# A change to a kernel

A Trainium2 kernel in Tile for eight cores. Each change is traced through the code before it is run; then its result is given, and at the end why.

## The inputs

From the reference program:

~~~python
kernel_name = 'mk_adj_ffn_d1_adj_r2_8495fe'
~~~

The reference program's inputs, by name, type and shape, before any split over the cores:

~~~text
x: bfloat16 [128, 128, 128]
adj: bfloat16 [128, 128, 128]
L0_gnn_Wq: bfloat16 [128, 128]
L0_gnn_bq: bfloat16 [128]
L0_gnn_Wk: bfloat16 [128, 128]
L0_gnn_bk: bfloat16 [128]
L0_gnn_Wv: bfloat16 [128, 128]
L0_gnn_bv: bfloat16 [128]
L0_gnn_Wo: bfloat16 [128, 128]
L0_gnn_bo: bfloat16 [128]
L0_ffn_Wr: bfloat16 [128, 8]
L0_ffn_W1s: bfloat16 [128, 512]
L0_ffn_b1s: bfloat16 [512]
L0_ffn_W2s: bfloat16 [512, 128]
L0_ffn_b2s: bfloat16 [128]
L0_ffn_W1p: bfloat16 [8, 128, 512]
L0_ffn_b1p: bfloat16 [8, 512]
L0_ffn_W2p: bfloat16 [8, 512, 128]
L0_ffn_b2p: bfloat16 [8, 128]
~~~

## The kernel

This version passes the check below.

~~~python
from concourse import mybir
import contextlib
import concourse.bass as bass
from concourse.libnrt import PhysicalAddress
from concourse.kernels.custom_comms.operand import get_peer_info
F32 = mybir.dt.float32
BF16 = mybir.dt.bfloat16
I32 = mybir.dt.int32
U32 = mybir.dt.uint32
ALU = mybir.AluOpType
ACTF = mybir.ActivationFunctionType
AX = mybir.AxisListType
NEG = -9000000000000000.0
NG = 16
GRP = 4
NGRP = NG // GRP
SPG = 2
CAP = SPG * GRP * 128
NB = (2 * CAP + 8 * 127) // 128
NBP = (NB + 1) // 2
W = GRP * 128
def input_shard_spec():
    ax = ("core_a", "core_b", "hbm")
    return {"x": (ax, None, None), "adj": (ax, None, None)}
def bc(ap, shape):
    return ap.to_broadcast(shape)
def kernel(tc, ins, outs):
    nc = tc.nc
    out = outs[0]
    x, adj = ins["x"], ins["adj"]
    V, S, P, T, SY = nc.vector, nc.scalar, nc.gpsimd, nc.tensor, nc.sync
    with tc.sbuf_pool(name="const", bufs=1) as cp, tc.sbuf_pool(name="work", bufs=2) as wp, tc.psum_pool(
        name="ps", bufs=1
    ) as pp, tc.tile_pool(name="dram", bufs=1, space=bass.MemoryType.DRAM) as dp, tc.manual_schedule(
        engines={mybir.EngineType.Activation, mybir.EngineType.PE, mybir.EngineType.DVE, mybir.EngineType.Pool}
    ):
        def big(shape, name):
            return pp.tile(shape, F32, name=name, tag="S", bufs=3)
        def small(shape, name, dt=F32):
            return pp.tile(shape, dt, name=name, tag="M", bufs=2)
        xa = [cp.tile([128, GRP, 128], BF16, name=f"xa{g}") for g in range(NGRP)]
        xr = [cp.tile([128, GRP, 128], BF16, name=f"xr{g}") for g in range(NGRP)]
        ad = [cp.tile([128, GRP, 128], BF16, name=f"ad{g}") for g in range(NGRP)]
        wqkv = cp.tile([128, 3, 128], BF16, name="wqkv")
        wo = cp.tile([128, 128], BF16, name="wo")
        brow = cp.tile([128, 128], BF16, name="brow")
        bcol = cp.tile([128, 3], BF16, name="bcol")
        wr = cp.tile([128, 8], BF16, name="wr")
        w1 = cp.tile([128, 9, 512], BF16, name="w1")
        w1f = cp.tile([128, 9, 512], BF16, name="w1f")
        w2 = cp.tile([128, 9, 4, 128], BF16, name="w2")
        b1 = cp.tile([1, 9, 512], BF16, name="b1")
        b2 = cp.tile([9, 128], BF16, name="b2")
        def gs(g):
            return slice(g * GRP, (g + 1) * GRP)
        def ld_x(g):
            SY.dma_start(out=xa[g][:], in_=x[gs(g), :, :].rearrange("g n d -> n g d"))
        def ld_adj(g):
            SY.dma_start(out=ad[g][:], in_=adj[gs(g), :, :].rearrange("g n d -> n g d"))
        def ld_xr(g):
            SY.dma_start(out=xr[g][:], in_=x[gs(g), :, :].rearrange("g (a j) d -> (g a) j d", j=GRP))
        ld_x(0)
        S.dma_start(out=wqkv[:, 0, :], in_=ins["L0_gnn_Wq"][:, :])
        S.dma_start(out=wqkv[:, 1, :], in_=ins["L0_gnn_Wk"][:, :])
        ld_adj(0)
        S.dma_start(out=bcol[:, 0:1], in_=ins["L0_gnn_bq"][:].unsqueeze(1))
        S.dma_start(out=bcol[:, 1:2], in_=ins["L0_gnn_bk"][:].unsqueeze(1))
        S.dma_start(out=wqkv[:, 2, :], in_=ins["L0_gnn_Wv"][:, :])
        S.dma_start(out=bcol[:, 2:3], in_=ins["L0_gnn_bv"][:].unsqueeze(1))
        ld_x(1)
        ld_adj(1)
        SY.dma_start(out=brow[:], in_=ins["L0_gnn_bo"][:].partition_broadcast(128))
        SY.dma_start(out=wo[:], in_=ins["L0_gnn_Wo"][:, :])
        SY.dma_start(out=wr[:], in_=ins["L0_ffn_Wr"][:, :])
        ld_xr(0)
        SY.dma_start(out=w1[:, 8, :], in_=ins["L0_ffn_W1s"][:, :])
        SY.dma_start(out=b1[:, 0:8, :], in_=ins["L0_ffn_b1p"][:, :].unsqueeze(0))
        SY.dma_start(out=b1[:, 8:9, :], in_=ins["L0_ffn_b1s"][:].unsqueeze(0).unsqueeze(0))
        SY.dma_start(out=b2[0:8, :], in_=ins["L0_ffn_b2p"][:, :])
        SY.dma_start(out=b2[8:9, :], in_=ins["L0_ffn_b2s"][:].unsqueeze(0))
        ld_x(2)
        ld_x(3)
        SY.dma_start(out=w1[:, 0:8, :], in_=ins["L0_ffn_W1p"][:, :, :].rearrange("e d f -> d e f"))
        ld_xr(1)
        SY.dma_start(out=w2[:, 8, :, :], in_=ins["L0_ffn_W2s"][:, :].rearrange("(c f) d -> f c d", c=4))
        for e in range(8):
            SY.dma_start(out=w2[:, e, :, :], in_=ins["L0_ffn_W2p"][e, :, :].rearrange("(c f) d -> f c d", c=4))
        ld_adj(2)
        ld_xr(2)
        ld_adj(3)
        ld_xr(3)
        fill = cp.tile([128, 512], BF16, name="fill")
        V.memset(fill[:], 0.0)
        ident = cp.tile([128, 128], BF16, name="ident")
        P.memset(ident[:], 1.0)
        P.affine_select(
            out=ident[:], in_=ident[:], pattern=[[-1, 128]], compare_op=ALU.is_equal, fill=0.0, base=0, channel_multiplier=1
        )
        mhalf = cp.tile([128, GRP, 1], F32, name="mhalf")
        P.memset(mhalf[:], -0.5)
        pi = cp.tile([128, 1], I32, name="pi")
        P.iota(pi[:], pattern=[[0, 1]], base=0, channel_multiplier=1)
        pv4 = cp.tile([128, 1], I32, name="pv4")
        V.tensor_scalar(pv4[:], pi[:], 4, 3, ALU.logical_shift_right, ALU.bitwise_and)
        hm = cp.tile([128, 4], F32, name="hm")
        for v in range(4):
            V.tensor_scalar(hm[:, v : v + 1], pv4[:], v, None, ALU.is_equal)
        bcf = cp.tile([128, 3], F32, name="bcf")
        io8 = cp.tile([128, GRP, 8], F32, name="io8")
        P.iota(io8[:], pattern=[[0, GRP], [1, 8]], base=0, channel_multiplier=0, allow_small_or_imprecise_dtypes=True)
        upper = cp.tile([128, 128], BF16, name="upper")
        P.memset(upper[:], 1.0)
        P.affine_select(
            out=upper[:], in_=upper[:], pattern=[[1, 128]], compare_op=ALU.is_gt, fill=0.0, base=0, channel_multiplier=-1
        )
        ecap = cp.tile([128, GRP, 8], F32, name="ecap")
        P.iota(ecap[:], pattern=[[0, GRP], [CAP, 8]], base=0, channel_multiplier=0, allow_small_or_imprecise_dtypes=True)
        lower8 = cp.tile([128, 8, 8], F32, name="lower8")
        P.memset(lower8[:], 1.0)
        P.affine_select(
            out=lower8[:], in_=lower8[:], pattern=[[1, 8], [-1, 8]], compare_op=ALU.is_ge, fill=0.0, base=0, channel_multiplier=0
        )
        iob = cp.tile([128, 2 * NBP, 8], F32, name="iob")
        P.iota(iob[:], pattern=[[1, 2 * NBP], [0, 8]], base=0, channel_multiplier=0, allow_small_or_imprecise_dtypes=True)
        zero = cp.tile([128, 512], BF16, name="zero")
        P.memset(zero[:], 0.0)
        xbuf = dp.tile([8 * CAP, 128], BF16, name="xbuf")
        ybuf = dp.tile([2 * NBP * 128, 128], BF16, name="ybuf")
        cen = cp.tile([128, 128], BF16, name="cen")
        V.tensor_scalar(cen[:], ident[:], -1.0 / 128, None, ALU.add)
        rinv = cp.tile([1, 128], BF16, name="rinv")
        V.memset(rinv[:], 1.0 / 128)
        ones = cp.tile([128, 128], BF16, name="ones")
        V.memset(ones[:], 1.0)
        x1 = [cp.tile([128, GRP, 128], F32, name=f"x1_{g}") for g in range(NGRP)]
        x2T = [cp.tile([128, W], BF16, name=f"x2T{g}") for g in range(NGRP)]
        gate = [cp.tile([128, GRP, 8], F32, name=f"gate{g}") for g in range(NGRP)]
        gT = [cp.tile([9, W], BF16, name=f"gT{g}") for g in range(NGRP)]
        wrs = cp.tile([128, 8], F32, name="wrs")
        vaug = [cp.tile([128, GRP, 8, 17], BF16, name=f"vaug{i}") for i in range(NGRP)]
        for v in vaug:
            P.memset(v[:, :, :, 16:17], 1.0)
        cbo = cp.tile([128, 128], F32, name="cbo")
        def ln_stats(src, tag, shift):
            st = wp.tile([128, GRP, 6], F32, name="lnst", tag=tag + "st")
            mv = wp.tile([128, GRP, 2], F32, name="lnmv", tag=tag + "mv")
            rs = wp.tile([128, GRP, 1], F32, name="lnrs", tag=tag + "rs")
            for j in range(GRP):
                V.bn_stats(st[:, j, :], src[:, j, :])
            for j in range(GRP):
                V.bn_aggr(mv[:, j, :], st[:, j, :])
            P.tensor_scalar(rs[:], mv[:, :, 1:2], 1e-5, None, ALU.add)
            P.tensor_tensor(rs[:], rs[:], mhalf[:], ALU.pow)
            if not shift:
                return mv, rs
            nb = wp.tile([128, GRP, 1], F32, name="lnnb", tag=tag + "nb")
            P.tensor_tensor(nb[:], mv[:, :, 0:1], rs[:], ALU.mult)
            P.tensor_scalar(nb[:], nb[:], -1.0, shift, ALU.mult, ALU.add)
            return rs, nb
        pre = {}
        def biases():
            V.tensor_copy(bcf[:, 1:3], bcol[:, 1:3])
            V.tensor_scalar(bcf[:, 0:1], bcol[:, 0:1], 0.25, None, ALU.mult)
        def outbias():
            pw = small([128, 128], "pbo")
            T.matmul(pw[:], lhsT=bc(bcol[:, 2:3], [128, 128]), rhs=wo[:], start=True, stop=True)
            V.tensor_tensor(cbo[:], pw[:], brow[:], ALU.add)
        def prologue(g):
            pre[g] = ln_stats(xa[g], "a", 0.0)
        def prologue1(g):
            mv, rs = pre[g]
            xn = wp.tile([128, GRP, 128], BF16, name="xn")
            for j in range(GRP):
                V.tensor_scalar(xn[:, j, :], xa[g][:, j, :], mv[:, j, 0:1], rs[:, j, :], ALU.subtract, ALU.mult)
            mb = wp.tile([128, GRP, 128], BF16, name="mb", bufs=3)
            V.tensor_scalar(mb[:], ad[g][:], 0.0, NEG, ALU.is_le, ALU.mult)
            if g == 0:
                biases()
            pre[g] = (xn, mb)
        def prologue2(g):
            xn, mb = pre[g]
            pt = small([128, GRP, 128], "pt", BF16)
            for j in range(GRP):
                T.transpose(pt[:, j, :], xn[:, j, :], ident[:])
            xT = wp.tile([128, W], BF16, name="xT")
            S.copy(xT[:], pt[:].rearrange("p a b -> p (a b)"))
            pre[g] = (xT, mb)
        def prologue3(g):
            xT, mb = pre[g]
            qb = wp.tile([128, W], BF16, name="qb")
            qT = wp.tile([128, GRP, 4, 128], BF16, name="qT", bufs=3)
            kT = wp.tile([128, W], BF16, name="kT", bufs=3)
            pq = small([128, W], "pq")
            T.matmul(pq[:], lhsT=wqkv[:, 0, :], rhs=xT[:], start=True, stop=True)
            S.activation(qb[:], pq[:], ACTF.Identity, bias=bcf[:, 0:1], scale=0.25)
            for v in range(4):
                (V if g < 2 else P).tensor_scalar(
                    qT[:, :, v, :], qb[:].rearrange("p (g n) -> p g n", g=GRP), hm[:, v : v + 1], None, ALU.mult
                )
            pre[g] = (xT, mb, qT, kT)
        def prologue4(g):
            xT, mb, qT, kT = pre[g]
            pk = small([128, W], "pk")
            T.matmul(pk[:], lhsT=wqkv[:, 1, :], rhs=xT[:], start=True, stop=True)
            S.activation(kT[:], pk[:], ACTF.Identity, bias=bcf[:, 1:2])
            pv = small([128, GRP, 128], "pv")
            for j in range(GRP):
                T.matmul(pv[:, j, :], lhsT=xT[:, j * 128 : (j + 1) * 128], rhs=wqkv[:, 2, :], start=True, stop=True)
            S.copy(vaug[g][:, :, :, 0:16], pv[:].rearrange("p g (h d) -> p g h d", h=8))
            pre[g] = (mb, qT, kT)
        aos = {}
        gr = {}
        def p1mask(n):
            g, a = divmod(n, GRP)
            mb = pre[g][0]
            s1 = big([128, 2, 4, 128], "s1")
            for i in range(2 if n % 2 == 0 else 0):
                T.matmul(
                    s1[:, i],
                    lhsT=ident[:],
                    rhs=bc(mb[:, a, :].unsqueeze(1), [128, 4, 128]),
                    start=True,
                    stop=False,
                    skip_group_check=True,
                )
            gr[n] = [s1]
        def p1scores(n):
            g, a = divmod(n, GRP)
            mb, qT, kT = pre[g]
            ns = slice(a * 128, a * 128 + 128)
            s1 = gr[n][0]
            for v in range(4):
                for i in range(2):
                    r = slice(64 * i, 64 * i + 64)
                    T.matmul(
                        s1[:, i, v, :],
                        lhsT=qT[r, a, v, :],
                        rhs=kT[r, ns],
                        start=n % 2 == 1,
                        stop=True,
                        skip_group_check=True,
                        tile_position=(64 * i, 0),
                    )
            nmb = wp.tile([128, 2, 4], BF16, name="nmb", bufs=4)
            if n % 2 == 0:
                V.tensor_reduce(nmb[:], s1[:], axis=AX.X, op=ALU.max, negate=True)
            else:
                dump = wp.tile([128, 2, 4, 128], BF16, name="dump")
                for i in range(2):
                    for v in range(4):
                        V.tensor_tensor_reduce(
                            dump[:, i, v, :],
                            s1[:, i, v, :],
                            mb[:, a, :],
                            -1.0,
                            3.0e38,
                            op0=ALU.add,
                            op1=ALU.min,
                            accum_out=nmb[:, i, v : v + 1],
                        )
            gr[n] = [nmb]
        def p2mask(n):
            g, a = divmod(n, GRP)
            mb = pre[g][0]
            s2 = big([128, 2, 4, 128], "s2")
            for i in range(2):
                T.matmul(
                    s2[:, i],
                    lhsT=mb[:, a, :],
                    rhs=bc(ident[:].unsqueeze(1), [128, 4, 128]),
                    start=True,
                    stop=False,
                    skip_group_check=True,
                )
            gr[n].append(s2)
        def p2scores(n):
            g, a = divmod(n, GRP)
            mb, qT, kT = pre[g]
            ns = slice(a * 128, a * 128 + 128)
            s2 = gr[n][1]
            for i in range(2):
                r = slice(64 * i, 64 * i + 64)
                T.matmul(
                    s2[:, i],
                    lhsT=kT[r, ns],
                    rhs=qT[r, a],
                    start=False,
                    stop=False,
                    skip_group_check=True,
                    tile_position=(64 * i, 0),
                )
        def p2max(n):
            nmb, s2 = gr[n]
            for i in range(2):
                for v in range(4):
                    T.matmul(
                        s2[:, i, v, :],
                        lhsT=bc(nmb[:, i, v : v + 1], [128, 128]),
                        rhs=ident[:],
                        start=False,
                        stop=True,
                        skip_group_check=True,
                    )
            pT = wp.tile([128, 8, 128], BF16, name="pT", bufs=3)
            S.activation(pT[:], s2[:].rearrange("p i v n -> p (i v) n"), ACTF.Exp)
            gr[n] = [pT]
        def values(n):
            g, a = divmod(n, GRP)
            if a == 0:
                aos[g] = wp.tile([128, GRP, 128], BF16, name="ao")
            ao = aos[g]
            pT = gr[n][0]
            po = small([128, 8, 17], "po")
            for h in range(8):
                T.matmul(po[:, h, :], lhsT=pT[:, h, :], rhs=vaug[g][:, a, h, :], start=True, stop=True)
            rc = wp.tile([128, 8, 1], F32, name="rc")
            V.reciprocal(rc[:], po[:, :, 16:17])
            V.tensor_tensor(
                ao[:, a, :].rearrange("p (h d) -> p h d", h=8), po[:, :, 0:16], bc(rc[:], [128, 8, 16]), ALU.mult
            )
        xbs = {}
        def tail0(g):
            xbs[g] = xb = wp.tile([128, GRP, 128], F32, name="xb")
            P.tensor_tensor(xb[:], xr[g][:], bc(cbo[:].unsqueeze(1), [128, GRP, 128]), ALU.add)
        def tail1(g):
            ao = aos[g]
            xb = xbs[g]
            pt2 = small([128, GRP, 128], "pt2", BF16)
            for j in range(GRP):
                T.transpose(pt2[:, j, :], ao[:, j, :], ident[:])
            aoT = wp.tile([128, GRP, 32, 4], BF16, name="aoT")
            S.copy(aoT[:].rearrange("p g a j -> p (g a j)"), pt2[:].rearrange("p a b -> p (a b)"))
            aos[g] = aoT, xb
        def tail1b(g):
            aoT, xb = aos[g]
            px = small([128, GRP, 128], "px")
            for j in range(GRP):
                T.matmul(px[:, j, :], lhsT=aoT[:, :, :, j], rhs=wo[:], start=True, stop=True)
            V.tensor_tensor(x1[g][:], px[:], xb[:], ALU.add)
        def tail1c(g):
            aos[g] = ln_stats(x1[g], "b", 1.0)
            V.memset(gT[g][:], 1.0)
        def tail1d(g):
            rs, nb = aos[g]
            x2 = wp.tile([128, GRP, 128], BF16, name="x2", bufs=3)
            x2s[g] = x2
            for j in range(GRP):
                V.tensor_scalar(x2[:, j, :], x1[g][:, j, :], rs[:, j, :], nb[:, j, :], ALU.mult, ALU.add)
            aos[g] = x2
        def tail2(g):
            x2 = aos[g]
            pt3 = small([128, GRP, 128], "pt3", BF16)
            for j in range(GRP):
                T.transpose(pt3[:, j, :], x2[:, j, :], ident[:])
            S.copy(x2T[g][:], pt3[:].rearrange("p a b -> p (a b)"))
        sent, wws, x2s, scatters = {}, {}, {}, []
        def ins_of(i):
            return getattr(i, "ins", i)
        def after(i, q):
            tc.add_manual_dep(
                ins_of(i),
                ins_of(q).name,
                mybir.DependencyInfo(mybir.DependencyClass.Sync, mybir.DependencyReason.DATA),
                reason="rows of the dispatch buffer",
            )
        def prefill():
            scatters.append(
                SY.dma_start(
                    out=xbuf[:, :].rearrange("(p a r) d -> p a (r d)", p=128, a=8 * CAP // 512),
                    in_=bc(zero[:].unsqueeze(1), [128, 8 * CAP // 512, 512]),
                )
            )
        def rank(g):
            oh, mk, ms = sent[g]
            pr = small([128, GRP, 8], "pr")
            for j in range(GRP):
                T.matmul(pr[:, j, :], lhsT=upper[:], rhs=mk[:, j, :], start=True, stop=False, skip_group_check=True)
                for q in range(j):
                    T.matmul(pr[:, j, :], lhsT=ones[:], rhs=mk[:, q, :], start=False, stop=False, skip_group_check=True)
                for h in range(g):
                    T.matmul(
                        pr[:, j, :], lhsT=ones[:], rhs=sent[h][2][:], start=False, stop=False, skip_group_check=True
                    )
                T.matmul(pr[:, j, :], lhsT=fill[:, 0:128], rhs=mk[:, j, :], start=False, stop=True, skip_group_check=True)
            rk = cp.tile([128, GRP, 8], F32, name=f"rk{g}")
            V.tensor_copy(rk[:], pr[:])
            sl = wp.tile([128, GRP, 8], F32, name="sl")
            V.tensor_tensor(sl[:], rk[:], ecap[:], ALU.add)
            sm = wp.tile([128, 2, GRP, 8], F32, name="slm")
            V.tensor_tensor(sm[:], oh[:], bc(sl[:].unsqueeze(1), [128, 2, GRP, 8]), ALU.mult)
            sf = wp.tile([128, 2, GRP], F32, name="slf")
            V.tensor_reduce(sf[:], sm[:], axis=AX.X, op=ALU.add)
            si = wp.tile([128, 2, GRP], I32, name="sli")
            V.tensor_copy(si[:], sf[:])
            m2 = wp.tile([128, 2, 8], BF16, name="m2")
            V.tensor_tensor(m2[:], mk[:, 0:2, :], mk[:, 2:4, :], ALU.add)
            V.tensor_tensor(ms[:], m2[:, 0, :], m2[:, 1, :], ALU.add)
            sent[g].append(rk)
            sis[g] = si
        sis = {}
        def scatter(g, lo, hi):
            si = sis[g]
            for c in range(2):
                for j in range(GRP):
                    if not lo <= c * GRP + j < hi:
                        continue
                    i = P.indirect_dma_start(
                        out=xbuf[:, :],
                        out_offset=bass.IndirectOffsetOnAxis(ap=si[:, c, j : j + 1], axis=0),
                        in_=x2s[g][:, j, :],
                        in_offset=None,
                    )
                    for q in scatters[1:]:
                        tc.declare_no_dep(ins_of(i), ins_of(q), reason="every choice has a row of its own")
                    after(i, scatters[0])
                    scatters.append(i)
        tab = {}
        def blocks():
            pc = small([128, 8], "pc")
            for h in range(SPG):
                T.matmul(pc[:], lhsT=ones[:], rhs=sent[h][2][:], start=(h == 0), stop=(h == SPG - 1))
            ni = cp.tile([128, 8], I32, name="ni")
            V.tensor_copy(ni[:], pc[:])
            V.tensor_scalar(ni[:], ni[:], 127, None, ALU.add)
            V.tensor_scalar(ni[:], ni[:], 7, None, ALU.logical_shift_right)
            nf = cp.tile([128, 8], F32, name="nf")
            V.tensor_copy(nf[:], ni[:])
            tri = cp.tile([128, 8, 8], F32, name="tri")
            V.tensor_tensor(tri[:], lower8[:], bc(nf[:].unsqueeze(1), [128, 8, 8]), ALU.mult)
            inc = cp.tile([128, 8], F32, name="inc")
            V.tensor_reduce(inc[:], tri[:], axis=AX.X, op=ALU.add)
            le = cp.tile([128, 2 * NBP, 8], F32, name="le")
            V.tensor_tensor(le[:], bc(inc[:].unsqueeze(1), [128, 2 * NBP, 8]), iob[:], ALU.is_le)
            tf = cp.tile([128, 2, 2 * NBP], F32, name="tf")
            V.tensor_reduce(tf[:, 0, :], le[:], axis=AX.X, op=ALU.add)
            V.tensor_tensor(le[:], le[:], bc(nf[:].unsqueeze(1), [128, 2 * NBP, 8]), ALU.mult)
            V.tensor_reduce(tf[:, 1, :], le[:], axis=AX.X, op=ALU.add)
            V.tensor_scalar(tf[:, 0, :], tf[:, 0, :], 7.0, None, ALU.min)
            V.tensor_tensor(tf[:, 1, :], iob[:, :, 0], tf[:, 1, :], ALU.subtract)
            V.tensor_scalar(tf[:, 1, :], tf[:, 1, :], CAP / 128 - 1.0, 128.0, ALU.min, ALU.mult)
            t2 = cp.tile([128, 2 * NBP], F32, name="t2")
            V.tensor_scalar(t2[:], tf[:, 0, :], float(CAP), None, ALU.mult)
            V.tensor_tensor(tf[:, 1, :], tf[:, 1, :], t2[:], ALU.add)
            V.tensor_scalar(tf[:, 0, :], tf[:, 0, :], 512.0, None, ALU.mult)
            ti = cp.tile([128, 2, 2 * NBP], I32, name="ti")
            V.tensor_copy(ti[:], tf[:])
            tab["ti"] = ti
            tab["inc"] = inc, nf
        def places():
            inc, nf = tab["inc"]
            V.tensor_tensor(inc[:], inc[:], nf[:], ALU.subtract)
            V.tensor_scalar(inc[:], inc[:], 128.0, None, ALU.mult)
            tab["yi"] = []
            for g in range(SPG):
                oh, rk = sent[g][0], sent[g][3]
                V.tensor_tensor(rk[:], rk[:], bc(inc[:].unsqueeze(1), [128, GRP, 8]), ALU.add)
                sm = wp.tile([128, 2, GRP, 8], F32, name="slm")
                V.tensor_tensor(sm[:], oh[:], bc(rk[:].unsqueeze(1), [128, 2, GRP, 8]), ALU.mult)
                sf = wp.tile([128, 2, GRP], F32, name="slf")
                V.tensor_reduce(sf[:], sm[:], axis=AX.X, op=ALU.add)
                yi = cp.tile([128, 2, GRP], I32, name=f"yi{g}")
                V.tensor_copy(yi[:], sf[:])
                tab["yi"].append(yi)
        def regs(c, lo, hi, engine, top):
            if lo >= hi:
                return
            _, vals = nc.values_load_multi_w_load_instructions(
                tab["ti"][0:1, c, lo:hi],
                engines=[engine],
                min_val=0,
                max_val=top,
                skip_runtime_bounds_check_because="both come from a count clamped to the experts and their rows",
            )
            for i, v in enumerate(vals):
                tab[c, lo + i] = v
        xs_in = {}
        def fetch(p):
            if (2 * p) % 8 == 0:
                regs(1, 2 * p, min(2 * p + 8, 2 * NBP), mybir.EngineType.SP, 8 * CAP - 128)
            xi = wp.tile([128, 2, 128], BF16, name="xi", bufs=4)
            for h in range(2):
                i = SY.dma_start(out=xi[:, h, :], in_=xbuf[bass.ds(tab[1, 2 * p + h], 128), :])
                for q in scatters:
                    after(i, q)
            xs_in[p] = xi
        def pair1(p):
            if (2 * p) % 8 == 0:
                regs(0, 2 * p, min(2 * p + 8, 2 * NBP), mybir.EngineType.PE, 7 * 512)
            xi = xs_in[p]
            pb = small([128, 2, 128], "pb", BF16)
            for h in range(2):
                T.transpose(pb[:, h, :], xi[:, h, :], ident[:])
            xbT = wp.tile([128, 2, 128], BF16, name="xbT", bufs=2)
            V.tensor_copy(xbT[:], pb[:])
            xs_in[p] = xbT
        def pair2(p):
            xbT = xs_in[p]
            ph = big([128, 2, 4, 128], "phs")
            for h in range(2):
                for c in range(4):
                    T.matmul(
                        ph[:, h, c, :],
                        lhsT=w1f[:].rearrange("p e f -> p (e f)")[:, c * 128 :][:, bass.ds(tab[0, 2 * p + h], 128)],
                        rhs=xbT[:, h, :],
                        start=True,
                        stop=True,
                    )
            hb = wp.tile([128, 2, 4, 128], BF16, name="hb", bufs=3)
            S.activation(hb[:], ph[:], ACTF.Gelu)
            xs_in[p] = hb
        def pair3(p):
            hb = xs_in[p]
            py = small([128, 2, 128], "py")
            for h in range(2):
                for c in range(4):
                    T.matmul(
                        py[:, h, :],
                        lhsT=hb[:, h, c, :],
                        rhs=w2[:].rearrange("p e c d -> p (e c d)")[:, c * 128 :][:, bass.ds(tab[0, 2 * p + h], 128)],
                        start=(c == 0),
                        stop=(c == 3),
                        skip_group_check=True,
                    )
            yb = wp.tile([128, 2, 128], BF16, name="yb", bufs=3)
            V.tensor_copy(yb[:], py[:])
            P.dma_start(out=ybuf[p * 256 : p * 256 + 256, :].rearrange("(h s) d -> s h d", h=2), in_=yb[:])
        def gather(g):
            yg = wp.tile([128, 2, GRP, 128], BF16, name="yg", bufs=SPG)
            for j in range(GRP):
                for c in range(2):
                    P.indirect_dma_start(
                        out=yg[:, c, j, :],
                        out_offset=None,
                        in_=ybuf[:, :],
                        in_offset=bass.IndirectOffsetOnAxis(ap=tab["yi"][g][:, c, j : j + 1], axis=0),
                    )
            sent[g] = yg
        def combine(g):
            yg, ww = sent[g], wws[g]
            dst = (x1[g], yos[g][:].rearrange("p (j d) -> p j d", j=GRP))
            for c in range(2):
                for j in range(GRP):
                    V.scalar_tensor_tensor(
                        dst[c][:, j, :], yg[:, c, j, :], ww[:, j, c : c + 1], x1[g][:, j, :], ALU.mult, ALU.add
                    )
        def tail3(g):
            pl = small([128, GRP, 8], "pl")
            for j in range(GRP):
                T.matmul(pl[:, j, :], lhsT=x2T[g][:, j * 128 : (j + 1) * 128], rhs=wr[:], start=True, stop=True)
            lg = wp.tile([128, GRP, 8], F32, name="lg")
            V.tensor_tensor(lg[:], pl[:], bc(wrs[:].unsqueeze(1), [128, GRP, 8]), ALU.subtract)
            t8 = wp.tile([128, GRP, 8], F32, name="t8")
            i8 = wp.tile([128, GRP, 8], U32, name="i8")
            for j in range(GRP):
                V.max(t8[:, j, :], lg[:, j, :])
            for j in range(GRP):
                V.max_index(i8[:, j, :], t8[:, j, :], lg[:, j, :])
            dl = wp.tile([128, GRP, 1], F32, name="dl")
            V.tensor_tensor(dl[:], t8[:, :, 0:1], t8[:, :, 1:2], ALU.subtract)
            th = wp.tile([128, GRP, 1], F32, name="th")
            S.activation(th[:], dl[:], ACTF.Tanh, scale=0.5)
            ib = wp.tile([128, GRP, 2], F32, name="ib")
            V.tensor_copy(ib[:], i8[:, :, 0:2])
            oh = wp.tile([128, 2, GRP, 8], F32, name="oh", bufs=NGRP)
            for c in range(2):
                V.tensor_tensor(oh[:, c], io8[:], bc(ib[:, :, c : c + 1], [128, GRP, 8]), ALU.is_equal)
            aos[g] = th, oh
            if g < SPG:
                mk = cp.tile([128, GRP, 8], BF16, name=f"mk{g}")
                V.tensor_tensor(mk[:], oh[:, 0], oh[:, 1], ALU.add)
                ms = cp.tile([128, 8], BF16, name=f"ms{g}")
                sent[g] = [oh, mk, ms]
        def tail3b(g):
            th, oh = aos[g]
            ww = wp.tile([128, GRP, 2], F32, name="ww", bufs=NGRP)
            V.tensor_scalar(ww[:, :, 0:1], th[:], 0.5, 0.5, ALU.mult, ALU.add)
            V.tensor_scalar(ww[:, :, 1:2], th[:], -0.5, 0.5, ALU.mult, ALU.add)
            wo2 = wp.tile([128, 2, GRP, 8], F32, name="wo2")
            for c in range(2):
                V.tensor_tensor(wo2[:, c], oh[:, c], bc(ww[:, :, c : c + 1], [128, GRP, 8]), ALU.mult)
            V.tensor_tensor(gate[g][:], wo2[:, 0], wo2[:, 1], ALU.add)
            wws[g] = ww
            gb = wp.tile([128, GRP, 8], BF16, name="gb")
            V.tensor_copy(gb[:], gate[g][:])
            aos[g] = gb
        def tail4(g):
            gb = aos[g]
            pg = small([8, GRP, 128], "pg", BF16)
            for j in range(GRP):
                T.transpose(pg[:, j, :], gb[:, j, :], ident[:])
            V.tensor_copy(gT[g][0:8, :], pg[:].rearrange("p a b -> p (a b)"))
        def rsum():
            pw = small([128, 8], "pw")
            T.matmul(pw[:], lhsT=ones[:], rhs=wr[:], start=True, stop=True)
            V.tensor_copy(wrs[:], pw[:])
        def fold(e):
            pw = small([128, 512], "pw1")
            T.matmul(pw[:], lhsT=cen[:], rhs=w1[:, e, :], start=True, stop=False)
            T.matmul(pw[:], lhsT=rinv[:], rhs=b1[:, e, :], start=False, stop=True)
            S.copy(w1f[:, e, :], pw[:])
        def warm(n):
            pw = big([128, 2, 512], "warm")
            for i in range(n):
                T.matmul(pw[:, i % 2, :], lhsT=fill[:, 0:128], rhs=fill[:], start=True, stop=True)
        blank = cp.tile([128, W], BF16, name="blank")
        evs = [cp.tile([128, 7, W], BF16, name=f"ev{g}") for g in range(NGRP)]
        yos = [cp.tile([128, W], BF16, name=f"yo{g}") for g in range(NGRP)]
        hs = {}
        opened = []
        def keep(n):
            if not opened:
                opened.append(big([128, 2, W], "ph"))
            for i in range(n):
                T.matmul(opened[0][:, i % 2, :], lhsT=fill[:, 0:128], rhs=fill[:], start=True, stop=True)
        def ffn1(k):
            g, e = dense[k]
            h = wp.tile([128, 4, W], BF16, name="h", bufs=3)
            for c in range(2):
                ph = opened.pop() if opened else big([128, 2, W], "ph")
                for d in range(2):
                    f0 = (2 * c + d) * 128
                    T.matmul(ph[:, d, :], lhsT=w1f[:, e, f0 : f0 + 128], rhs=x2T[g][:], start=True, stop=True)
                S.activation(h[:, 2 * c : 2 * c + 2, :], ph[:], ACTF.Gelu)
            hs[k] = h
        def ffn2(k):
            g, e = dense[k]
            h, yo = hs[k], yos[g]
            po = small([128, GRP, 128], "pf")
            for j in range(GRP):
                for c in range(4):
                    T.matmul(
                        po[:, j, :],
                        lhsT=h[:, c, j * 128 : (j + 1) * 128],
                        rhs=w2[:, e, c, :],
                        start=(c == 0),
                        stop=(c == 3 and e != 8),
                        skip_group_check=True,
                    )
                if e == 8:
                    T.matmul(
                        po[:, j, :],
                        lhsT=gT[g][:, j * 128 : (j + 1) * 128],
                        rhs=b2[:],
                        start=False,
                        stop=True,
                        skip_group_check=True,
                    )
            xs = x1[g]
            if e == 8:
                V.tensor_tensor(xs[:], po[:], xs[:], ALU.add)
            else:
                dst = yo[:].rearrange("p (j d) -> p j d", j=GRP) if e == 7 else xs
                for j in range(GRP):
                    V.scalar_tensor_tensor(
                        dst[:, j, :], po[:, j, :], gate[g][:, j, e : e + 1], xs[:, j, :], ALU.mult, ALU.add
                    )
        def store(g):
            yo = yos[g]
            ev = evs[g]
            place = {p.to_logical(): p for p in map(PhysicalAddress.from_phys, range(128))}
            cc = ex[0]
            recv = cc.sems[g]
            for arm in tc.SwitchCoreId([mybir.EngineType.Pool], n=128):
                rank = arm.logical % 8
                root = place[arm.logical - rank]
                if rank == 0:
                    inc = 0
                    for r in range(1, 8):
                        inc += get_peer_info(place[arm.logical + r], root).peer_dma_mask.bit_count()
                    cc.wait_entry_barrier(synchronizes=[ev[:]])
                    cc.wait_inc(recv, inc, acquire=[ev[:]])
                else:
                    to = get_peer_info(arm.pa, root)
                    cc.remote_dma(
                        ev[:, rank - 1, :],
                        yo[:],
                        remote_sem=recv,
                        pid=root.pnc,
                        routing_id=root.rid,
                        dma_engine_mask=to.peer_dma_mask,
                    )
            view = out[:, :, :].rearrange("(r u) (a j) d -> u a r (j d)", r=8, j=GRP)[gs(g)].rearrange(
                "u a r f -> (u a) r f"
            )
            SY.dma_start(out=view[:, 0, :], in_=yo[:])
            SY.dma_start(out=view[:, 1:8, :], in_=ev[:])
        TT = [tail1, tail1b, tail1c, tail1d, tail2, tail3, tail3b, tail4]
        Q = [prologue, prologue1, prologue2, prologue3, prologue4]
        extra = {i: [] for i in range(NG + 40)}
        for g in range(NGRP):
            for i, f in enumerate(TT):
                extra[4 * g + 5 + i + 2 * (g == 3)].append((f, g))
        for g, steps in ((2, (1, 2, 3, 4, 5)), (3, (3, 5, 6, 7, 8))):
            for i, f in zip(steps, Q):
                extra[i].insert(0, (f, g)) if f is prologue else extra[i].append((f, g))
        extra[0] += [(prologue2, 1), (outbias,)]
        extra[1] += [(prologue3, 1)]
        extra[2] += [(prologue4, 1), (rsum,)]
        for i, e in zip((3, 4, 7, 8, 10, 11, 12, 14, 15), (8, 0, 1, 2, 3, 4, 5, 6, 7)):
            extra[i].append((fold, e))
        extra[2].append((prefill,))
        for g in range(NGRP):
            extra[4 * g + 3].insert(0, (tail0, g))
        def clear(g):
            if g == 0:
                V.memset(blank[:], 0.0)
            SY.dma_start(out=evs[g][:], in_=bc(blank[:].unsqueeze(1), [128, 7, W]))
        for g in range(NGRP):
            extra[9].append((clear, g))
        ex = []
        exits = contextlib.ExitStack()
        def enter():
            ex.append(
                exits.enter_context(
                    tc.collective(replica_groups=[list(range(8))], shared_outs=[e[:] for e in evs], sems=NGRP)
                )
            )
        extra[14].append((enter,))
        order = [0, 1, 2, 3, 8, 4, 5, 6, 7]
        dense = [(0, 8), (1, 8)] + [(2, e) for e in order] + [(3, e) for e in order]
        for g in range(SPG):
            extra[4 * g + 11].insert(0, (scatter, g, 0, 2))
            extra[4 * g + 11].insert(0, (rank, g))
            extra[4 * g + 11].append((scatter, g, 2, 8))
        t0 = 4 * SPG + 8
        extra[t0].append((blocks,))
        for i in range(4):
            extra[t0 + 1].append((fetch, i))
        extra[t0 + 5].append((places,))
        t1 = 2 * (t0 + 3)
        halves = {}
        for p in range(NBP + 3):
            st = halves.setdefault(t1 + p // 2, [])
            if p >= 3:
                st.append((pair3, p - 3))
            if 1 <= p <= NBP:
                st.append((pair2, p - 1))
            if p < NBP:
                st.append((pair1, p))
                if p + 4 < NBP:
                    st.append((fetch, p + 4))
        post = {i: [] for i in range(NG + 40)}
        t2 = (t1 + (NBP + 3) // 2) // 2 + 1
        for g in range(SPG):
            extra[t2].append((gather, g))
            post[t2 + 5 + 5 * g].append((combine, g))
            post[t2 + 5 + 5 * g].append((store, g))
        warm(18)
        prologue(0)
        prologue(1)
        prologue1(0)
        prologue2(0)
        warm(4)
        prologue3(0)
        prologue4(0)
        prologue1(1)
        p1mask(0)
        p1scores(0)
        for n in range(NG):
            if n + 1 < NG:
                p1mask(n + 1)
            for f, *args in extra[n]:
                f(*args)
            p2mask(n)
            if n:
                values(n - 1)
            p2scores(n)
            if n + 1 < NG:
                p1scores(n + 1)
            p2max(n)
        keep(4)
        tail4(1)
        keep(4)
        values(NG - 1)
        ffn1(0)
        for f, *args in extra[NG]:
            if f is not tail4:
                f(*args)
            if f is tail1d:
                ffn1(1)
        for k in range(len(dense)):
            if 0 < k < len(dense) - 1:
                ffn1(k + 1)
            for f, *args in halves.get(2 * (NG + 1 + k), []):
                f(*args)
            for f, *args in extra[NG + 1 + k]:
                f(*args)
            ffn2(k)
            for f, *args in halves.get(2 * (NG + 1 + k) + 1, []):
                f(*args)
            for f, *args in post[NG + 1 + k]:
                f(*args)
            if dense[k][0] >= SPG and dense[k][1] == 7:
                store(dense[k][0])
        exits.close()
~~~

## The check

Each version is built for the chip and then run in the instruction-level simulator with its race detector on. The run must end, and the outputs must be finite and agree with the reference within bounds. A version can fail by a data race, a semaphore race, a deadlock, NaN or inf, wrong values, a read of memory that it has not written, or a refusal by the build. The simulator fills memory that was never written with NaN and refuses most reads of bytes that still belong to an earlier tile. Tile gives a tile its slot at its first write; tiles of one tag take their slots in the order in which the code first writes them, while other ready work may be reordered; a deadlock over slots is found when the kernel is built.

## Change 1, to the kernel above

~~~diff
--- before.py
+++ after.py
@@ -14,11 +14,12 @@
 NG = 16
 GRP = 4
 NGRP = NG // GRP
-SPG = 2
+SPG = 3
 CAP = SPG * GRP * 128
 NB = (2 * CAP + 8 * 127) // 128
 NBP = (NB + 1) // 2
 W = GRP * 128
+ROW = 130
 def input_shard_spec():
     ax = ("core_a", "core_b", "hbm")
     return {"x": (ax, None, None), "adj": (ax, None, None)}
@@ -122,10 +123,19 @@
         )
         iob = cp.tile([128, 2 * NBP, 8], F32, name="iob")
         P.iota(iob[:], pattern=[[1, 2 * NBP], [0, 8]], base=0, channel_multiplier=0, allow_small_or_imprecise_dtypes=True)
-        zero = cp.tile([128, 512], BF16, name="zero")
-        P.memset(zero[:], 0.0)
-        xbuf = dp.tile([8 * CAP, 128], BF16, name="xbuf")
-        ybuf = dp.tile([2 * NBP * 128, 128], BF16, name="ybuf")
+        empty = cp.tile([128, 4, ROW], BF16, name="empty")
+        P.memset(empty[:], 0.0)
+        P.memset(empty[:, :, 128:ROW], 100.0)
+        xbuf = dp.tile([8 * CAP, ROW], BF16, name="xbuf")
+        ybuf = dp.tile([SPG * 2 * W, 128], BF16, name="ybuf")
+        x2s = [cp.tile([128, 2, GRP, ROW], BF16, name=f"x2d{g}") for g in range(SPG)]
+        for g in range(SPG):
+            P.iota(
+                x2s[g][:].bitcast(I32)[:, :, :, 64],
+                pattern=[[W, 2], [128, GRP]],
+                base=g * 2 * W,
+                channel_multiplier=1,
+            )
         cen = cp.tile([128, 128], BF16, name="cen")
         V.tensor_scalar(cen[:], ident[:], -1.0 / 128, None, ALU.add)
         rinv = cp.tile([1, 128], BF16, name="rinv")
@@ -339,13 +349,14 @@
             V.tensor_tensor(x1[g][:], px[:], xb[:], ALU.add)
         def tail1c(g):
             aos[g] = ln_stats(x1[g], "b", 1.0)
+        def tail1d(g):
             V.memset(gT[g][:], 1.0)
-        def tail1d(g):
             rs, nb = aos[g]
-            x2 = wp.tile([128, GRP, 128], BF16, name="x2", bufs=3)
-            x2s[g] = x2
+            x2 = x2s[g][:, 0, :, 0:128] if g < SPG else wp.tile([128, GRP, 128], BF16, name="x2")
             for j in range(GRP):
                 V.tensor_scalar(x2[:, j, :], x1[g][:, j, :], rs[:, j, :], nb[:, j, :], ALU.mult, ALU.add)
+            if g < SPG:
+                V.tensor_copy(x2s[g][:, 1, :, 0:128], x2)
             aos[g] = x2
         def tail2(g):
             x2 = aos[g]
@@ -353,7 +364,7 @@
             for j in range(GRP):
                 T.transpose(pt3[:, j, :], x2[:, j, :], ident[:])
             S.copy(x2T[g][:], pt3[:].rearrange("p a b -> p (a b)"))
-        sent, wws, x2s, scatters = {}, {}, {}, []
+        sent, wws, scatters, returns = {}, {}, [], []
         def ins_of(i):
             return getattr(i, "ins", i)
         def after(i, q):
@@ -366,8 +377,8 @@
         def prefill():
             scatters.append(
                 SY.dma_start(
-                    out=xbuf[:, :].rearrange("(p a r) d -> p a (r d)", p=128, a=8 * CAP // 512),
-                    in_=bc(zero[:].unsqueeze(1), [128, 8 * CAP // 512, 512]),
+                    out=xbuf[:, :].rearrange("(p a r) d -> p a (r d)", p=128, r=4),
+                    in_=bc(empty[:].rearrange("p r d -> p (r d)").unsqueeze(1), [128, 8 * CAP // 512, 4 * ROW]),
                 )
             )
         def rank(g):
@@ -407,7 +418,7 @@
                     i = P.indirect_dma_start(
                         out=xbuf[:, :],
                         out_offset=bass.IndirectOffsetOnAxis(ap=si[:, c, j : j + 1], axis=0),
-                        in_=x2s[g][:, j, :],
+                        in_=x2s[g][:, c, j, :],
                         in_offset=None,
                     )
                     for q in scatters[1:]:
@@ -446,21 +457,6 @@
             V.tensor_copy(ti[:], tf[:])
             tab["ti"] = ti
             tab["inc"] = inc, nf
-        def places():
-            inc, nf = tab["inc"]
-            V.tensor_tensor(inc[:], inc[:], nf[:], ALU.subtract)
-            V.tensor_scalar(inc[:], inc[:], 128.0, None, ALU.mult)
-            tab["yi"] = []
-            for g in range(SPG):
-                oh, rk = sent[g][0], sent[g][3]
-                V.tensor_tensor(rk[:], rk[:], bc(inc[:].unsqueeze(1), [128, GRP, 8]), ALU.add)
-                sm = wp.tile([128, 2, GRP, 8], F32, name="slm")
-                V.tensor_tensor(sm[:], oh[:], bc(rk[:].unsqueeze(1), [128, 2, GRP, 8]), ALU.mult)
-                sf = wp.tile([128, 2, GRP], F32, name="slf")
-                V.tensor_reduce(sf[:], sm[:], axis=AX.X, op=ALU.add)
-                yi = cp.tile([128, 2, GRP], I32, name=f"yi{g}")
-                V.tensor_copy(yi[:], sf[:])
-                tab["yi"].append(yi)
         def regs(c, lo, hi, engine, top):
             if lo >= hi:
                 return
@@ -473,23 +469,23 @@
             )
             for i, v in enumerate(vals):
                 tab[c, lo + i] = v
-        xs_in = {}
+        xs_in, rows = {}, {}
         def fetch(p):
             if (2 * p) % 8 == 0:
                 regs(1, 2 * p, min(2 * p + 8, 2 * NBP), mybir.EngineType.SP, 8 * CAP - 128)
-            xi = wp.tile([128, 2, 128], BF16, name="xi", bufs=4)
+            xi = wp.tile([128, 2, ROW], BF16, name="xi", bufs=8)
             for h in range(2):
                 i = SY.dma_start(out=xi[:, h, :], in_=xbuf[bass.ds(tab[1, 2 * p + h], 128), :])
                 for q in scatters:
                     after(i, q)
-            xs_in[p] = xi
+            xs_in[p] = rows[p] = xi
         def pair1(p):
             if (2 * p) % 8 == 0:
                 regs(0, 2 * p, min(2 * p + 8, 2 * NBP), mybir.EngineType.PE, 7 * 512)
             xi = xs_in[p]
             pb = small([128, 2, 128], "pb", BF16)
             for h in range(2):
-                T.transpose(pb[:, h, :], xi[:, h, :], ident[:])
+                T.transpose(pb[:, h, :], xi[:, h, 0:128], ident[:])
             xbT = wp.tile([128, 2, 128], BF16, name="xbT", bufs=2)
             V.tensor_copy(xbT[:], pb[:])
             xs_in[p] = xbT
@@ -523,17 +519,25 @@
                     )
             yb = wp.tile([128, 2, 128], BF16, name="yb", bufs=3)
             V.tensor_copy(yb[:], py[:])
-            P.dma_start(out=ybuf[p * 256 : p * 256 + 256, :].rearrange("(h s) d -> s h d", h=2), in_=yb[:])
-        def gather(g):
+            for h in range(2):
+                i = P.indirect_dma_start(
+                    out=ybuf[:, :],
+                    out_offset=bass.IndirectOffsetOnAxis(ap=rows[p][:].bitcast(I32)[:, h, 64:65], axis=0),
+                    in_=yb[:, h, :],
+                    in_offset=None,
+                    bounds_check=SPG * 2 * W - 1,
+                    oob_is_err=False,
+                )
+                for q in returns:
+                    tc.declare_no_dep(ins_of(i), ins_of(q), reason="every choice has an output row of its own")
+                returns.append(i)
+        def collect(g):
             yg = wp.tile([128, 2, GRP, 128], BF16, name="yg", bufs=SPG)
-            for j in range(GRP):
-                for c in range(2):
-                    P.indirect_dma_start(
-                        out=yg[:, c, j, :],
-                        out_offset=None,
-                        in_=ybuf[:, :],
-                        in_offset=bass.IndirectOffsetOnAxis(ap=tab["yi"][g][:, c, j : j + 1], axis=0),
-                    )
+            i = S.dma_start(
+                out=yg[:], in_=ybuf[g * 2 * W : (g + 1) * 2 * W, :].rearrange("(c j p) d -> p c j d", c=2, j=GRP)
+            )
+            for q in returns:
+                after(i, q)
             sent[g] = yg
         def combine(g):
             yg, ww = sent[g], wws[g]
@@ -696,7 +700,7 @@
         extra[0] += [(prologue2, 1), (outbias,)]
         extra[1] += [(prologue3, 1)]
         extra[2] += [(prologue4, 1), (rsum,)]
-        for i, e in zip((3, 4, 7, 8, 10, 11, 12, 14, 15), (8, 0, 1, 2, 3, 4, 5, 6, 7)):
+        for i, e in zip((3, 4, 7, 8, 10, 11), (8, 0, 1, 2, 3, 4)):
             extra[i].append((fold, e))
         extra[2].append((prefill,))
         for g in range(NGRP):
@@ -717,17 +721,21 @@
             )
         extra[14].append((enter,))
         order = [0, 1, 2, 3, 8, 4, 5, 6, 7]
-        dense = [(0, 8), (1, 8)] + [(2, e) for e in order] + [(3, e) for e in order]
-        for g in range(SPG):
+        dense = [(g, 8) for g in range(SPG)] + [(3, e) for e in order]
+        for g in range(2):
             extra[4 * g + 11].insert(0, (scatter, g, 0, 2))
             extra[4 * g + 11].insert(0, (rank, g))
             extra[4 * g + 11].append((scatter, g, 2, 8))
-        t0 = 4 * SPG + 8
-        extra[t0].append((blocks,))
-        for i in range(4):
-            extra[t0 + 1].append((fetch, i))
-        extra[t0 + 5].append((places,))
-        t1 = 2 * (t0 + 3)
+        pre_, post = {i: [] for i in range(NG)}, {i: [] for i in range(NG)}
+        pre_[0] = [(tail2, 2)]
+        post[0] = [(tail1, 3), (fold, 5)]
+        pre_[1] = [(tail3, 2)]
+        post[1] = [(tail1b, 3), (rank, 2), (tail3b, 2), (tail1c, 3), (scatter, 2, 0, 8), (fold, 6)]
+        pre_[2] = [(tail4, 2)]
+        post[2] = [(tail1d, 3), (fold, 7), (tail2, 3), (blocks,)] + [(fetch, i) for i in range(4)]
+        pre_[3] = [(tail3, 3), (tail3b, 3)]
+        pre_[4] = [(tail4, 3)]
+        t1 = 2 * 7
         halves = {}
         for p in range(NBP + 3):
             st = halves.setdefault(t1 + p // 2, [])
@@ -739,12 +747,6 @@
                 st.append((pair1, p))
                 if p + 4 < NBP:
                     st.append((fetch, p + 4))
-        post = {i: [] for i in range(NG + 40)}
-        t2 = (t1 + (NBP + 3) // 2) // 2 + 1
-        for g in range(SPG):
-            extra[t2].append((gather, g))
-            post[t2 + 5 + 5 * g].append((combine, g))
-            post[t2 + 5 + 5 * g].append((store, g))
         warm(18)
         prologue(0)
         prologue(1)
@@ -773,23 +775,26 @@
         keep(4)
         values(NG - 1)
         ffn1(0)
-        for f, *args in extra[NG]:
-            if f is not tail4:
+        tail1d(2)
+        ffn1(1)
+        for k in range(len(dense)):
+            if k in range(1, len(dense) - 1) and k != 2:
+                ffn1(k + 1)
+            for f, *args in halves.get(2 * k, []):
                 f(*args)
-            if f is tail1d:
-                ffn1(1)
-        for k in range(len(dense)):
-            if 0 < k < len(dense) - 1:
-                ffn1(k + 1)
-            for f, *args in halves.get(2 * (NG + 1 + k), []):
-                f(*args)
-            for f, *args in extra[NG + 1 + k]:
+            for f, *args in pre_[k]:
                 f(*args)
             ffn2(k)
-            for f, *args in halves.get(2 * (NG + 1 + k) + 1, []):
+            for f, *args in halves.get(2 * k + 1, []):
                 f(*args)
-            for f, *args in post[NG + 1 + k]:
+            for f, *args in post[k]:
                 f(*args)
-            if dense[k][0] >= SPG and dense[k][1] == 7:
-                store(dense[k][0])
+            if k == 2:
+                ffn1(k + 1)
+        store(3)
+        for g in range(SPG):
+            collect(g)
+        for g in range(SPG):
+            combine(g)
+            store(g)
         exits.close()
~~~

### Trace

1. The diff in order.
 - `SPG` 2 to 3, `ROW = 130`: CAP = 1536, NB = 4088 // 128 = 31, NBP = 16.
 - `zero` becomes `empty` [128,4,130]. `xbuf` is [12288,130] and `ybuf` is [3072,128].
 - New `x2d{g}` tiles carry an I32 in elements 128 and 129.
 - `tail1d` takes the `gT` memset and writes both copies of `x2`.
 - `prefill` and `scatter` move 130-element rows.
 - `places` is removed. `xi` gets 8 slots and `rows[p]` keeps each one.
 - `pair3` scatters to `ybuf` with a bounds check. `collect` replaces `gather`.
 - The schedule after NG is rebuilt with `pre_`, `post` and t1 = 14.

2. Row layout. A row is 260 bytes, so the I32 view has 65 words and word 64 covers elements 128 and 129. The iota gives g·1024 + c·512 + j·128 + p. The last is 2·1024 + 512 + 384 + 127 = 3071, and `ybuf` ends at row 3071. `collect` splits as `(c j p)`, the same order. `x2s` is fully written before `scatter`: columns 0:128 of both copies in `tail1d`, and the word by iota. Closed.

3. Can the integer bits become NaN? A value up to 3071 has a zero high half and a low half up to 0x0BFF, a finite bf16. The transpose reads `xi[:, h, 0:128]` only. In the fill, 100.0 is 0x42C8, so the word is 0x42C842C8, far above `SPG * 2 * W - 1` and skipped with `oob_is_err=False`.

4. Prefill shape. 12288 / 128 = 96 rows per partition, r = 4, a = 24. The source is [128, 24, 520], and 8·1536 // 512 = 24. Every byte of `xbuf` is written, and the scatters wait by `after(i, scatters[0])`. Fetches wait on the whole `scatters` list. Group 2's scatter in `post[1]` precedes `blocks` and `fetch` in `post[2]`, so the list is complete.

5. Does the new schedule run each tail once, in order? Group 1's `tail4` is called by hand.
 - Group 2: `tail1`, `tail1b` and `tail1c` at 13 to 15, `tail1d(2)` by hand, `tail2` at k=0, `tail3` in `pre_[1]`, then `rank`, `tail3b` and `scatter`, with `tail4` in `pre_[2]` before `ffn2(2)`.
 - Group 3: `tail1` at post 0, `tail1b` and `tail1c` at post 1, `tail1d` and `tail2` at post 2, then `ffn1(3)` at the end of k=2. `tail3` and `tail3b` precede `ffn2(3)`. `tail4` at k=4 precedes expert 8 at k=7.
 - Folds 5, 6 and 7 end at k=2, and the first dynamic `w1f` read comes at k=7.

6. Halves. p runs 0 to 18 at index 14 + p//2, so 14 to 23, which is k = 7 to 11 in both halves. All 16 pairs finish before `store(3)` and `collect`.

7. Slots. At index p, `fetch(p+4)` takes the slot of p−4, whose `pair3` was emitted at index p−1; live range p−3 to p+4 is eight. `yg` has three slots for three collects. `h` has at most two or three live. `x2` from the work pool is now used for group 3 alone. No tile needs a slot freed later on its own engine, so no cycle appears. The `store` order 3, 0, 1, 2 is the same on every core, with a semaphore per group.

8. Space. Const tiles sum to about 120,300 bytes per partition and work tiles to about 81,100, near 201,400 together. The Trainium skill's SBUF page leaves about 208 KiB, or 212,992 bytes. There is room of more than 11 KB.

9. Is every row of `ybuf` written before `collect`? Each token has two distinct experts, so an expert receives at most 1536 rows, which is CAP. The sum of ceilings is at most 31 blocks, inside 32. Hence all 3072 rows are returned, and `after(i, q)` covers all 32 entries of `returns`.

10. Removed ordering: `tc.declare_no_dep(ins_of(i), ins_of(q), reason="every choice has an output row of its own")`. Is that true for the spare blocks? For b at or above the total, `le` counts 8 and is clamted to 7, and `tf[:, 1, :]` becomes b − total(nf). The spare blocks therefore point at expert 7's blocks 0, 1, 2 and so on. Formerly a spare block wrote `ybuf` at its own p·256, which nobody read. Now it carries the real indices of expert 7's choices in that block, and they are in bounds.

11. A worked case: 28 real blocks and expert 7 owning 4, b = 24 to 27. Then b = 28 fetches expert 7 block 0, the same rows as b = 24. Pair 12 and pair 14 both write those `ybuf` rows. With at most 31 real blocks among 32, b = 31 is always spare, so a repeat occurs whenever expert 7 has enough blocks to match a spare index, and b = total always hits block 0 if expert 7 has any row.

12. Does another line order the two writes? `yb` has 3 slots, so the copy for pair p waits for the return of p−3. Pair 14 waits for pair 11, not for 12. The repeat distance is expert 7's block count, 3 or 4 at an even load of 384 rows, so one or two pairs. The `xi` reuse reaches back eight pairs. Both DMAs issue from the Pool queue, but the Trainium skill's DMA page states that two DMAs through the same engine or queue are not ordered in their writes; only the completion semaphore orders them. The declaration removes the one wait that Tile would have drawn.

13. Values under that overlap. Both writers use expert 7's weights (offset 7·512) and the same rows, so the bytes are equal and either order gives the right answer. Wrong values are not expected; only the unordered access remains.

14. Weighing. Shapes, indices, space and slot order close. The one open fault is the pair of unordered writes to the same `ybuf` rows from a spare block and expert 7's block, arising for any near-even routing. A detector that tracks actual rows would report it; one that honours the declaration, or takes one queue as ordered, would let it through with correct numbers. The forecast is a data race on `ybuf`, with a pass as the close alternative.

Verdict before the run: it fails with a data race (chance of passing: 47 in 100).

### Result

The version failed with a data race.

~~~text
concourse.bass_interp.WorkerRaceCondition: Worker process crashed during simulation: 1 (exit code 1), 2 (exit code 1), 3 (exit code 1), 4 (exit code 1), 5 (exit code 1), 6 (exit code 1), 7 (exit code 1), 8 (exit code 1)
Worker 1 raised bass_rust.RaceCondition: Single-core race (core 0)
WRITE(ybuf_198) without proper synchronization with prior op WRITE(ybuf_198) that updates DMASW1_88 to 112, but this WRITE only waited on DMASW1_88 >= 96. Both are SDMA packets (numbered per (queue, engine) ring, over the whole run, in the order their producers registered them): prior is packet #49 on SWDGE queue 0 (qPoolDynamic) engine 0; current is packet #52 on SWDGE queue 0 (qPoolDynamic) engine 0: same ring (engine 0), but no packet from #49 up to (not including) #52 carries DMB or WB, and a bit on the later packet itself orders nothing before it. Remedy: DMB or WB on the earlier packet ( [cut]
Prior Instruction I-2725 :  PL DMACopy wait:S[DMASW1_88]>=96 out=[dt.bfloat16@ybuf_198_set:[[128, 3072], [1, 128]]] in=[dt.bfloat16@yb_2718_set+128:[[256, 128], [1, 128]], dt.int32@xi_2431_set+129:[[130, 128], [1, 1]], R[Pool_val_3071_2723]] queue=qPoolDynamic mode=Copy oob_is_err=False cce_op=AluOpType.bypass single_packet=False ant_dge_precooked=False  update:S[DMASW1_88]+=16 layer=timed_kernel
Current Instruction I-2783 :  PL DMACopy wait:S[DVE_88]>=421 out=[dt.bfloat16@ybuf_198_set:[[128, 3072], [1, 128]]] in=[dt.bfloat16@yb_2779_set:[[256, 128], [1, 128]], dt.int32@xi_2524_set+64:[[130, 128], [1, 1]], R[Pool_val_3071_2781]] queue=qPoolDynamic mode=Copy oob_is_err=False cce_op=AluOpType.bypass single_packet=False ant_dge_precooked=False  update:S[DMASW4_88]+=16 layer=timed_kernel
~~~

## Trying a fix

Steps 10 to 12 found this fault. Packets #49 and #52 are two Pool returns to `ybuf` three apart, h=1 (`xi_2431_set+129`) then h=0 (`xi_2524_set+64`), likely blocks 25 and 28. A repair must order spare blocks' writes; blocks below 2·CAP/128 = 24 are always real, so only later ones need waits.

~~~diff
--- before.py
+++ after.py
@@ -530,5 +530,8 @@
                 )
                 for q in returns:
-                    tc.declare_no_dep(ins_of(i), ins_of(q), reason="every choice has an output row of its own")
+                    if 2 * p + h < 2 * CAP // 128:
+                        tc.declare_no_dep(ins_of(i), ins_of(q), reason="every choice has an output row of its own")
+                    else:
+                        after(i, q)
                 returns.append(i)
         def collect(g):
~~~

A group of 3072 choices fills at least 24 blocks, so returns 0 to 23 never share a row. Every later return, spare or real, now waits for all earlier ones, and a repeated row is rewritten with equal bytes. All waits point backwards, so no cycle arises. The remaining risks are the number of waits on one Pool transfer and a fault in `collect` or the stores that this race hid. Chance of passing: 80 in 100.

The patched version passed the check.

The pass bears out the cause, though not on a chip, where the patched version was not run. The race is cured with more order than needed: real blocks from 24 on now wait too. "A repair must order spare blocks' writes" is too strong: `blocks` could instead send spare blocks to rows that hold only the prefill, whose index `bounds_check` skips, so that no row is written twice.

## Why change 1 failed

The deciding rule is in the message and on the Trainium skill's DMA page: sharing a ring does not order two writes. Before the change, `pair3` wrote each pair of blocks, spare or real, to 256 rows of `ybuf` of its own, so the clamp in `blocks` did no harm.

On a chip both writes carry expert 7's result for the same rows, equal bytes in either order, and `collect` waits for all. By the code only the checker objects (not run).

The trace in hindsight. Steps 10 to 12 decided it. Step 11's worked case took four blocks for expert 7; the packet distance points to three, one of the two counts that step 12 gave. The result settles step 14's doubt: the detector takes neither the declaration nor the shared queue as an order between two writes. Step 13's equal bytes follow from the code; the patched version still writes the repeated rows and passes, which agrees with them.

To carry over. When a scatter takes its destination rows from data fetched per block and its dependencies are declared away, compute where the padding blocks read: clamped indices can repeat a real block and write its rows twice.
